# Placement of the per-trip buffer-release waits in the TensorE and ScalarE loops (GNN, LSTM, both FFNs)

A Trainium2 kernel in raw Bass, reviewed for correctness before it was run.

## The reference

~~~python
import numpy as np
import jax
import jax.numpy as jnp
def _softmax(x, axis=-1):
    return jax.nn.softmax(x, axis=axis)
def _gelu(x):
    return jax.nn.gelu(x, approximate=True)
def _silu(x):
    return jax.nn.silu(x)
def _sigmoid(x):
    return jax.nn.sigmoid(x)
def _layernorm(x, axis=-1, eps=1e-05):
    m = jnp.mean(x, axis=axis, keepdims=True)
    v = jnp.var(x, axis=axis, keepdims=True)
    return (x - m) / jnp.sqrt(v + eps)
def _scatter_add(tgt, idx, src, axis=0):
    return tgt.at[idx].add(src)
def _segment_sum(src, seg, n):
    return jax.ops.segment_sum(src, seg, n)
kernel_name = 'mk_adj_ffn_d2_adj_r2_ccca41'
def setup_inputs(seed: int=0):
    np.random.seed(seed)
    _w = jnp.asarray
    def _rec_inputs():
        import jax
        import jax.numpy as jnp
        _gk = jax.random.key(seed)
        x = -0.000125 + 0.9999 * jax.random.normal(jax.random.fold_in(_gk, 1), (128, 64, 128), jnp.float32)
        _a = jax.random.bernoulli(jax.random.fold_in(_gk, 2), 0.125, (64, 64))
        _a = jnp.logical_or(_a, jnp.swapaxes(_a, -1, -2))
        _a = jnp.logical_or(_a, jnp.eye(64, dtype=bool))
        _af = _a.astype(jnp.float32)
        _af = _af * jax.random.uniform(jax.random.fold_in(_gk, 3), (64, 64), jnp.float32, 0.05, 0.000488281)
        adj = _af
        return (x, adj)
    x, adj = _rec_inputs()
    def _L0_gnn_setup():
        import jax, jax.numpy as jnp
        import numpy as np
        B, T, D, H = (64, 1024, 128, 128)
        MAX_SKIP = 4
        def _lstm_last(Wih, Whh, bih, bhh, xs):
            N, _, Hd = xs.shape
            bias = bih + bhh
            def step(carry, x_t):
                h, c = carry
                g = x_t @ Wih.T + h @ Whh.T + bias
                i, f, gg, o = jnp.split(g, 4, axis=-1)
                c = jax.nn.sigmoid(f) * c + jax.nn.sigmoid(i) * jnp.tanh(gg)
                h = jax.nn.sigmoid(o) * jnp.tanh(c)
                return ((h, c), None)
            init = (jnp.zeros((N, Hd), xs.dtype), jnp.zeros((N, Hd), xs.dtype))
            (h_last, _), _ = jax.lax.scan(step, init, jnp.swapaxes(xs, 0, 1))
            return h_last
        key = jax.random.key(seed)
        ks = jax.random.split(key, 8)
        s = 0.05
        x = jax.random.normal(ks[0], (B, T, D), jnp.float32)
        adj = jax.random.uniform(ks[1], (T, T), jnp.float32) / T
        Wg0 = jax.random.normal(ks[2], (D, H), jnp.float32) * s
        bg0 = jnp.zeros((H,), jnp.float32)
        Wg1 = jax.random.normal(ks[3], (H, H), jnp.float32) * s
        bg1 = jnp.zeros((H,), jnp.float32)
        Wih = jax.random.normal(ks[4], (MAX_SKIP, 4 * H, H), jnp.float32) * s
        Whh = jax.random.normal(ks[5], (MAX_SKIP, 4 * H, H), jnp.float32) * s
        bih = jax.random.normal(ks[6], (MAX_SKIP, 4 * H), jnp.float32) * s
        bhh = jax.random.normal(ks[7], (MAX_SKIP, 4 * H), jnp.float32) * s
        return dict(x=x, adj=adj, Wg0=Wg0, bg0=bg0, Wg1=Wg1, bg1=bg1, Wih=Wih, Whh=Whh, bih=bih, bhh=bhh)
    _L0_gnn_all = _L0_gnn_setup()
    _L0_gnn_in = {k: v for k, v in _L0_gnn_all.items() if k in ('Wg0', 'bg0', 'Wg1', 'bg1', 'Wih', 'Whh', 'bih', 'bhh')}
    del _L0_gnn_all
    def _L0_ffn_setup():
        import jax, jax.numpy as jnp
        import numpy as np
        B, K, D = (256, 16, 128)
        E = 32
        H = int(D * 0.25)
        key = jax.random.key(seed)
        ks = jax.random.split(key, 7)
        d_rs = D ** (-0.5)
        h_rs = H ** (-0.5)
        x = jax.random.normal(ks[0], (B, K, D), dtype=jnp.float32)
        router_w = jax.random.uniform(ks[1], (E, D), jnp.float32, -d_rs, d_rs)
        router_b = jax.random.uniform(ks[2], (E,), jnp.float32, -d_rs, d_rs)
        W1 = jax.random.uniform(ks[3], (E, D, H), jnp.float32, -h_rs, h_rs)
        b1 = jax.random.uniform(ks[4], (E, H), jnp.float32, -h_rs, h_rs)
        W2 = jax.random.uniform(ks[5], (E, H, D), jnp.float32, -d_rs, d_rs)
        b2 = jax.random.uniform(ks[6], (E, D), jnp.float32, -d_rs, d_rs)
        return {'x': x, 'router_w': router_w, 'router_b': router_b, 'W1': W1, 'b1': b1, 'W2': W2, 'b2': b2}
    _L0_ffn_all = _L0_ffn_setup()
    _L0_ffn_in = {k: v for k, v in _L0_ffn_all.items() if k in ('router_w', 'router_b', 'W1', 'b1', 'W2', 'b2')}
    del _L0_ffn_all
    def _L1_gnn_setup():
        import jax, jax.numpy as jnp
        import numpy as np
        B, N, D_IN, HID, D_OUT = (64, 512, 128, 128, 128)
        key = jax.random.key(seed)
        kf, ka, kw1, kw2 = jax.random.split(key, 4)
        features = jax.random.normal(kf, (B, N, D_IN), dtype=jnp.float32)
        A = jax.random.uniform(ka, (N, N), dtype=jnp.float32)
        A = 0.5 * (A + A.T)
        lim1 = float(np.sqrt(6.0 / (D_IN + HID)))
        lim2 = float(np.sqrt(6.0 / (HID + D_OUT)))
        W1 = jax.random.uniform(kw1, (D_IN, HID), minval=-lim1, maxval=lim1, dtype=jnp.float32)
        b1 = jnp.zeros((HID,), jnp.float32)
        W2 = jax.random.uniform(kw2, (HID, D_OUT), minval=-lim2, maxval=lim2, dtype=jnp.float32)
        b2 = jnp.zeros((D_OUT,), jnp.float32)
        return {'features': features, 'A': A, 'W1': W1, 'b1': b1, 'W2': W2, 'b2': b2}
    _L1_gnn_all = _L1_gnn_setup()
    _L1_gnn_in = {k: v for k, v in _L1_gnn_all.items() if k in ('W1', 'b1', 'W2', 'b2')}
    del _L1_gnn_all
    def _L1_ffn_setup():
        import jax, jax.numpy as jnp
        import numpy as np
        TOP_K = 2
        key = jax.random.key(seed)
        ks = jax.random.split(key, 4)
        B, L, D, H, E = (8, 2048, 128, 512, 8)
        s = 0.02
        return {'x': jax.random.normal(ks[0], (B, L, D), jnp.float32), 'Wg': jax.random.normal(ks[1], (D, E), jnp.float32) * s, 'bg': jnp.zeros((E,), jnp.float32), 'W1': jax.random.normal(ks[2], (E, D, H), jnp.float32) * s, 'b1': jnp.zeros((E, H), jnp.float32), 'W2': jax.random.normal(ks[3], (E, H, D), jnp.float32) * s, 'b2': jnp.zeros((E, D), jnp.float32)}
    _L1_ffn_all = _L1_ffn_setup()
    _L1_ffn_in = {k: v for k, v in _L1_ffn_all.items() if k in ('Wg', 'bg', 'W1', 'b1', 'W2', 'b2')}
    del _L1_ffn_all
    return {'x': x, 'adj': adj, 'L0_gnn_Wg0': _L0_gnn_in['Wg0'], 'L0_gnn_bg0': _L0_gnn_in['bg0'], 'L0_gnn_Wg1': _L0_gnn_in['Wg1'], 'L0_gnn_bg1': _L0_gnn_in['bg1'], 'L0_gnn_Wih': _L0_gnn_in['Wih'], 'L0_gnn_Whh': _L0_gnn_in['Whh'], 'L0_gnn_bih': _L0_gnn_in['bih'], 'L0_gnn_bhh': _L0_gnn_in['bhh'], 'L0_ffn_router_w': _L0_ffn_in['router_w'], 'L0_ffn_router_b': _L0_ffn_in['router_b'], 'L0_ffn_W1': _L0_ffn_in['W1'], 'L0_ffn_b1': _L0_ffn_in['b1'], 'L0_ffn_W2': _L0_ffn_in['W2'], 'L0_ffn_b2': _L0_ffn_in['b2'], 'L1_gnn_W1': _L1_gnn_in['W1'], 'L1_gnn_b1': _L1_gnn_in['b1'], 'L1_gnn_W2': _L1_gnn_in['W2'], 'L1_gnn_b2': _L1_gnn_in['b2'], 'L1_ffn_Wg': _L1_ffn_in['Wg'], 'L1_ffn_bg': _L1_ffn_in['bg'], 'L1_ffn_W1': _L1_ffn_in['W1'], 'L1_ffn_b1': _L1_ffn_in['b1'], 'L1_ffn_W2': _L1_ffn_in['W2'], 'L1_ffn_b2': _L1_ffn_in['b2']}
def reference(x, adj, L0_gnn_Wg0, L0_gnn_bg0, L0_gnn_Wg1, L0_gnn_bg1, L0_gnn_Wih, L0_gnn_Whh, L0_gnn_bih, L0_gnn_bhh, L0_ffn_router_w, L0_ffn_router_b, L0_ffn_W1, L0_ffn_b1, L0_ffn_W2, L0_ffn_b2, L1_gnn_W1, L1_gnn_b1, L1_gnn_W2, L1_gnn_b2, L1_ffn_Wg, L1_ffn_bg, L1_ffn_W1, L1_ffn_b1, L1_ffn_W2, L1_ffn_b2):
    import jax
    import jax.numpy as jnp
    def _L0_gnn_ref(x, adj, Wg0, bg0, Wg1, bg1, Wih, Whh, bih, bhh):
        import jax, jax.numpy as jnp
        import numpy as np
        B, T, D, H = (64, 1024, 128, 128)
        MAX_SKIP = 4
        def _lstm_last(Wih, Whh, bih, bhh, xs):
            N, _, Hd = xs.shape
            bias = bih + bhh
            def step(carry, x_t):
                h, c = carry
                g = x_t @ Wih.T + h @ Whh.T + bias
                i, f, gg, o = jnp.split(g, 4, axis=-1)
                c = jax.nn.sigmoid(f) * c + jax.nn.sigmoid(i) * jnp.tanh(gg)
                h = jax.nn.sigmoid(o) * jnp.tanh(c)
                return ((h, c), None)
            init = (jnp.zeros((N, Hd), xs.dtype), jnp.zeros((N, Hd), xs.dtype))
            (h_last, _), _ = jax.lax.scan(step, init, jnp.swapaxes(xs, 0, 1))
            return h_last
        h = jax.nn.relu(jnp.einsum('ts,bsh->bth', adj, x @ Wg0 + bg0))
        h = jax.nn.relu(jnp.einsum('ts,bsh->bth', adj, h @ Wg1 + bg1))
        Bv, Tv, Hd = h.shape
        for p in range(1, MAX_SKIP + 1):
            nw = Tv // p
            wins = h[:, :nw * p, :].reshape(Bv * nw, p, Hd)
            last = _lstm_last(Wih[p - 1], Whh[p - 1], bih[p - 1], bhh[p - 1], wins)
            idx = jnp.arange(nw) * p + (p - 1)
            h = h.at[:, idx, :].set(last.reshape(Bv, nw, Hd))
        return h
    def _L0_ffn_ref(x, router_w, router_b, W1, b1, W2, b2):
        import jax, jax.numpy as jnp
        import numpy as np
        B, K, D = (256, 16, 128)
        E = 32
        H = int(D * 0.25)
        xf = x.reshape(-1, D)
        logits = xf @ router_w.T + router_b
        idx = jnp.argmax(logits, axis=-1)
        w1t = jnp.take(W1, idx, axis=0)
        h = jnp.einsum('nd,ndh->nh', xf, w1t) + jnp.take(b1, idx, axis=0)
        h = jax.nn.relu(h)
        w2t = jnp.take(W2, idx, axis=0)
        out = jnp.einsum('nh,nhd->nd', h, w2t) + jnp.take(b2, idx, axis=0)
        out = jax.nn.relu(out)
        return out.reshape(x.shape)
    def _L1_gnn_ref(features, A, W1, b1, W2, b2):
        import jax, jax.numpy as jnp
        import numpy as np
        B, N, D_IN, HID, D_OUT = (64, 512, 128, 128, 128)
        deg = jnp.sum(A, axis=0) + jnp.sum(A, axis=1) - jnp.diagonal(A)
        d_inv_sqrt = jnp.where(deg > 0, jax.lax.rsqrt(deg), 0.0)
        L = jnp.diag(deg) - A
        L_norm = d_inv_sqrt[:, None] * L * d_inv_sqrt[None, :]
        _, U = jnp.linalg.eigh(L_norm)
        agg = jnp.einsum('mn,bnd->bmd', U.T, features)
        h = jax.nn.relu(agg @ W1 + b1)
        out = h @ W2 + b2
        return jnp.einsum('nm,bmd->bnd', U, out)
    def _L1_ffn_ref(x, Wg, bg, W1, b1, W2, b2):
        import jax, jax.numpy as jnp
        import numpy as np
        TOP_K = 2
        B, L, D = x.shape
        E = W1.shape[0]
        xf = x.reshape(-1, D)
        gate_logits = xf @ Wg + bg
        top_w, top_i = jax.lax.top_k(gate_logits, TOP_K)
        top_w = jax.nn.softmax(top_w, axis=-1)
        w_dense = jnp.sum(jax.nn.one_hot(top_i, E, dtype=xf.dtype) * top_w[..., None], axis=1)
        out = jnp.zeros_like(xf)
        for e in range(E):
            h = jax.nn.gelu(xf @ W1[e] + b1[e], approximate=False)
            out = out + w_dense[:, e:e + 1] * (h @ W2[e] + b2[e])
        return out.reshape(B, L, D)
    x = x + _L0_gnn_ref(_layernorm(x, axis=-1), adj, L0_gnn_Wg0, L0_gnn_bg0, L0_gnn_Wg1, L0_gnn_bg1, L0_gnn_Wih, L0_gnn_Whh, L0_gnn_bih, L0_gnn_bhh)
    x = x + _L0_ffn_ref(_layernorm(x, axis=-1), L0_ffn_router_w, L0_ffn_router_b, L0_ffn_W1, L0_ffn_b1, L0_ffn_W2, L0_ffn_b2)
    x = x + _L1_gnn_ref(_layernorm(x, axis=-1), adj, L1_gnn_W1, L1_gnn_b1, L1_gnn_W2, L1_gnn_b2)
    x = x + _L1_ffn_ref(_layernorm(x, axis=-1), L1_ffn_Wg, L1_ffn_bg, L1_ffn_W1, L1_ffn_b1, L1_ffn_W2, L1_ffn_b2)
    return x
_drawn_inputs = setup_inputs
def setup_inputs(seed=0):
    import zlib
    import numpy as np
    out = dict(_drawn_inputs(seed))
    spreads = {'L0_gnn_bg0': (0.0, 0.8),
     'L0_gnn_bg1': (0.0, 0.748),
     'L1_gnn_b1': (0.0, 0.1),
     'L1_gnn_b2': (0.0, 0.1),
     'L1_ffn_bg': (0.0, 0.1),
     'L1_ffn_b1': (0.0, 0.568),
     'L1_ffn_b2': (0.0, 0.1)}
    factors = {'L0_gnn_Wg0': 8.0,
     'L0_gnn_Wg1': 7.66,
     'L0_gnn_Wih': 3.815,
     'L0_gnn_Whh': 4.927,
     'L0_ffn_b1': 3.698}
    for name, (base, spread) in spreads.items():
        noise = np.random.default_rng([zlib.crc32(name.encode()), seed]).standard_normal(out[name].shape)
        drawn = base * np.exp(spread * noise) if base else spread * noise
        out[name] = jnp.asarray(drawn.astype(out[name].dtype))
    for name, factor in factors.items():
        out[name] = (out[name] * factor).astype(out[name].dtype)
    return out
~~~

## The kernel before

This version passed the check below.

Parts that the change does not touch are left out, as marked.

~~~python
from contextlib import ExitStack
import concourse.bass as bass
from concourse import mybir
F32 = mybir.dt.float32
BF16 = mybir.dt.bfloat16
ALU = mybir.AluOpType
ACT = mybir.ActivationFunctionType
AX = mybir.AxisListType
P = 128
D = 128
NODES = 64
BATCH = 128
TOK = BATCH * NODES
TILE = 512
NT = TOK // TILE
GROUP = 4
SKIPS = 4
E0, H0 = 32, 32
C0 = E0 * H0 // P
E1, H1 = 8, 512
C1 = H1 // P
EPS = 1e-5
SHIFTS = 48
PASSES = 5
LEAF = 16
LEAF_SWEEPS = 48
BIG = 2.0 ** 100
# ... lines 28 to 37 left out
def build(nc, xT, adj, adjT, wg, bg0, bg1, wihT, whhT, bih, bhh, rwT, rb, f0w1, f0b1, f0w2, f0b2,
          g1w, g1b1, g1b2, wgate, bgate, f1w1, f1b1, f1w2, f1b2, outT):
    with ExitStack() as ctx:
        def sb(name, shape, dt=F32):
            return ctx.enter_context(nc.sbuf_tensor(name, shape, dt))
        def sem(name):
            return ctx.enter_context(nc.semaphore(name))
        X = sb("X", [P, TOK])
        Hh = sb("Hh", [P, TOK])
        WG = sb("WG", [P, 2, D])
        BG = sb("BG", [P, 2, D])
        WIH = sb("WIH", [P, SKIPS, 4, D])
        WHH = sb("WHH", [P, SKIPS, 4, D])
        BL = sb("BL", [P, 2, SKIPS, 4])
        RW = sb("RW", [P, E0])
        RB = sb("RB", [P, E0])
# ... lines 54 to 60 left out
        WGATE = sb("WGATE", [P, E1])
        BGATE = sb("BGATE", [P, E1])
# ... lines 63 to 78 left out
        MIX_A = sb("MIX_A", [P, P])
        MIX_U = sb("MIX_U", [P, P])
        MIX_UT = sb("MIX_UT", [P, P])
        CX = sb("CX", [P, GROUP, TILE])
        SQ = sb("SQ", [P, GROUP, TILE])
        RS = sb("RS", [P, GROUP, TILE])
        NX = sb("NX", [P, GROUP, TILE])
        PS = ctx.enter_context(nc.psum_tensor("PS", [P, 8, TILE], F32))
        LG = sb("LG", [P, GROUP * 4, E0])
# ... lines 88 to 90 left out
        OHT = RS[0:E0, :, :]
        NOT0 = sb("NOT0", [E0, GROUP, TILE], BF16)
        ONE1 = sb("ONE1", [P, 2, GROUP * 4, E1])
        WD = sb("WD", [P, 2, GROUP * 4, E1])
        GW3 = sb("GW3", [P, GROUP * 4, E1, 3], BF16)
        WT3 = sb("WT3", [3 * E1, GROUP, TILE], BF16)
        WB, PR = SQ[:, 0:2, :], SQ[:, 2:4, :]
        BLS = sb("BLS", [P, SKIPS, 4])
        GT = (CX, SQ)
        CC, TC, HS = RS[:, 0:2, :], RS[:, 2:4, :], NX[:, 0:2, :]
# ... lines 101 to 103 left out
        ADJ = sb("ADJ", [NODES, NODES])
        ADJT = sb("ADJT", [NODES, NODES])
        mix_zero = sem("mix_zero")
        WLOADS = [
# ... lines 108 to 115 left out
        N_LOADS = len(WLOADS) + 2
        AQ = sb("AQ", [NODES, 2 * NODES])
        COL = sb("COL", [NODES, 2])
        RHS = sb("RHS", [NODES, NODES + 1])
        ROWS = sb("ROWS", [NODES, NODES + 1])
        sc = sb("sc", [NODES, 24])
        VC = sb("VC", [NODES, 4])
        ROWT = sb("ROWT", [NODES, 3, NODES])
        NE2 = sb("NE2", [NODES, 2, NODES])
        TMP = sb("TMP", [NODES, 2, NODES])
        XB = sb("XB", [NODES, NODES, SHIFTS])
        LAM = sb("LAM", [NODES, SHIFTS])
        REC = sb("REC", [NODES, SHIFTS])
        QQ = sb("QQ", [NODES, 2 * NODES])
        RR = sb("RR", [NODES, 2 * NODES])
        ZZ = sb("ZZ", [NODES, 6, NODES])
        lf = sb("lf", [NODES, 24, LEAF + 1])
        UU = sb("UU", [NODES, 2, NODES])
# ... lines 134 to 139 left out
        N_CONST = 1
        S = {}
        LN = "mean cent sq var sd rec norm "
        for st, names in (("g0", LN + "y1 y1s m1 g y2 y2s m2 out"),
                          ("f0", "res " + LN + "lg lgs small oh ohT ohs hid act o fin out"),
                          ("g1", LN + "y1 y1s m1 g y2 y2s m2 out"),
                          ("f1", LN + "lg lgs small gap sig w3 wT wTs hid act wb wbs o prod out")):
            for n in names.split():
                S[st, n] = sem(f"{st}_{n}")
        L = {(p, n): sem(f"lstm{p}_{n}") for p in range(1, SKIPS + 1) for n in ("gate", "act", "fc", "ig", "c", "tc", "h")}
# ... lines 150 to 164 left out
        GATES = (0, 2, 1, 3)
        @block.sync
        def _(sp):
# ... lines 168 to 179 left out
            for m, (mix, u) in enumerate(((MIX_U, 0), (MIX_UT, 1))):
                for r in range(2):
                    blk = slice(r * NODES, (r + 1) * NODES)
                    sp.dma_start(mix[blk, blk], UU[:, u, :]).then_inc(mixes_ready, 16)
            with sp.Fori(0, NT) as t:
                sp.wait_ge(S["f1", "out"], t + 1)
                sp.dma_start(outT[:, tok(t)], X[:, tok(t)]).then_inc(stored, 16)
            sp.wait_ge(stored, 16 * NT)
        @block.gpsimd
        def _(pool):
# ... lines 190 to 225 left out
        def _(dve):
# ... lines 227 to 298 left out
            DR, ER, EP = ROWT[:, 0, :], ROWT[:, 1, :], ROWT[:, 2, :]
# ... lines 300 to 345 left out
            GM, EQ = ZZ[:, 0, :], ZZ[:, 1, :]
# ... lines 347 to 355 left out
            CD, CU, ZD, ZU = (ZZ[:, k, :] for k in (2, 3, 4, 5))
# ... lines 357 to 469 left out
            ch(v.tensor_scalar(s(1), s(1), 0.5, None, ALU.is_gt))
            def choose(out, a, b, flag):
                ch(v.tensor_tensor(s(2), a, b, ALU.subtract))
                ch(v.scalar_tensor_tensor(out, s(2), flag, b, ALU.mult, ALU.add))
            choose(s(12), s(8), s(10), s(1))
            choose(s(13), s(9), s(11), s(1))
            ch(v.tensor_scalar(s(14), ZD[:, 0:1], 0.0, 0.5, ALU.is_gt, ALU.subtract))
            ch(v.tensor_tensor(s(14), s(14), s(19), ALU.mult))
            choose(s(15), s(12), s(14), s(13))
            choose(s(16), s(20), s(15), s(21))
            ask_pe(v.tensor_scalar(ZZ[:, 0, :], ZD, s(16), 2.0, ALU.mult, ALU.mult))
            ask_pe(v.tensor_copy(ZZ[:, 1, :], PS[0:NODES, 0, 0:NODES]))
            ch(v.tensor_copy(UU[:, :, :], PS[0:NODES, 1, 0:2 * NODES].rearrange("p (a b) -> p a b", a=2)))
            v.nop().then_inc(mixes_ready, 1)
            def at(st, n, g, u=0, per=1):
                dve.wait_ge(S[st, n], g * (GROUP * per) + u + 1)
            def whole(st, n, g):
                dve.wait_ge(S[st, n], g * GROUP + GROUP)
            def centre(st, g):
                for u in range(GROUP):
                    at(st, "mean", g, u)
                    v.tensor_tensor(CX[:, u, :], X[:, tok(g * GROUP + u)], PS[:, u, :], ALU.subtract)\
                     .then_inc(S[st, "cent"], 1)
            def normalise(st, g):
                for u in range(GROUP):
                    at(st, "sd", g, u)
                    v.reciprocal(RS[:, u, :], RS[:, u, :]).then_inc(S[st, "rec"], 1)
                for u in range(GROUP):
                    at(st, "rec", g, u)
                    v.tensor_tensor(NX[:, u, :], CX[:, u, :], RS[:, u, :], ALU.mult).then_inc(S[st, "norm"], 1)
            def blocks(x):
                return x.rearrange("p (q d) -> p q d", q=TILE // P)
            def row_bias(row):
                return row.unsqueeze(1).to_broadcast([P, TILE // P, D])
            dve.wait_ge(ld_w, 16 * N_LOADS)
            v.tensor_tensor(BLS[:, :, :], BL[:, 0, :, :], BL[:, 1, :, :], ALU.add).then_inc(bl_sum, 1)
            with dve.Fori(0, NT // GROUP) as g:
                centre("g0", g)
                normalise("g0", g)
                for k, (src, dst) in enumerate((("y1", "y1s"), ("y2", "y2s"))):
                    for u in range(GROUP):
                        at("g0", src, g, u)
                        v.tensor_tensor(blocks(SQ[:, u, :]), blocks(PS[:, u, :]), row_bias(BG[:, k, :]), ALU.add)\
                         .then_inc(S["g0", dst], 1)
            for p in range(1, SKIPS + 1):
                windows, batches, pairs = plan(p)
                cols = windows * batches
                with dve.Fori(0, pairs) as i:
                    for t in range(p):
                        for u in range(2):
                            n = i * (2 * p) + (2 * t + u)
                            gate = lambda k: GT[u][:, k, 0:cols]
                            c, tc = CC[:, u, 0:cols], TC[:, u, 0:cols]
                            if t == 0:
                                dve.wait_ge(L[p, "act"], n + 1)
                                v.tensor_tensor(c, gate(0), gate(2), ALU.mult).then_inc(L[p, "c"], 1)
                            else:
                                dve.wait_ge(L[p, "act"], n + 1)
                                v.tensor_tensor(c, c, gate(1), ALU.mult).then_inc(L[p, "fc"], 1)
                                v.tensor_tensor(gate(0), gate(0), gate(2), ALU.mult).then_inc(L[p, "fc"], 1)
                                dve.wait_ge(L[p, "fc"], i * (4 * (p - 1)) + 4 * (t - 1) + 2 * u + 2)
                                v.tensor_tensor(c, c, gate(0), ALU.add).then_inc(L[p, "c"], 1)
                        for u in range(2):
                            n = i * (2 * p) + (2 * t + u)
                            dve.wait_ge(L[p, "tc"], n + 1)
                            h = window(p, i * 2 + u, p - 1) if t == p - 1 else wide(HS[:, u, :], p)
                            v.tensor_tensor(h, wide(GT[u][:, 3, :], p), wide(TC[:, u, :], p), ALU.mult)\
                             .then_inc(L[p, "h"], 1)
            def first_of(eq, one, width, peak, source, small):
                iota = iota_e[:, 0:width].unsqueeze(1).to_broadcast([P, GROUP * 4, width])
                def spread(x):
                    return x.unsqueeze(2).to_broadcast([P, GROUP * 4, width])
                small(v.tensor_reduce(M16[:, peak, :], source, AX.X, ALU.max))
                small(v.tensor_tensor(eq, source, spread(M16[:, peak, :]), ALU.is_ge))
                small(v.tensor_tensor(eq, eq, iota, ALU.mult))
                small(v.tensor_reduce(M16[:, 5, :], eq, AX.X, ALU.min))
                small(v.tensor_tensor(one, spread(M16[:, 5, :]), iota, ALU.is_equal))
            with dve.Fori(0, NT // GROUP) as g:
                dve.sem_clear(S["f0", "small"])
                for u in range(GROUP):
                    t = g * GROUP + u
                    v.tensor_tensor(X[:, tok(t)], X[:, tok(t)], Hh[:, tok(t)], ALU.add).then_inc(S["f0", "res"], 1)
                centre("f0", g)
                normalise("f0", g)
                for u in range(GROUP):
                    at("f0", "lg", g, u)
                    v.tensor_tensor(LG[:, 4 * u:4 * u + 4, :], PS[:, u, 0:4 * E0].rearrange("p (q e) -> p q e", q=4),
                                    RB[:, :].unsqueeze(1).to_broadcast([P, 4, E0]), ALU.add)\
                     .then_inc(S["f0", "lgs"], 1)
                whole("f0", "lgs", g)
                first_of(EQ0[:, :, :], ONE0[:, :, :], E0, 0, LG[:, :, :], Chain(dve, S["f0", "small"]))
                v.nop().then_inc(S["f0", "oh"], 1)
                for u in range(GROUP):
                    at("f0", "ohT", g, u)
                    v.tensor_copy(OHT[:, u, :], PS[0:E0, 4 + u, :]).then_inc(S["f0", "ohs"], 1)
                    v.tensor_scalar(NOT0[:, u, :], PS[0:E0, 4 + u, :], -1.0, 1.0, ALU.mult, ALU.add)\
                     .then_inc(S["f0", "ohs"], 1)
                for u in range(GROUP):
                    t = g * GROUP + u
                    at("f0", "fin", g, u)
                    v.scalar_tensor_tensor(X[:, tok(t)], PS[:, 4 + u, :], 0.0, X[:, tok(t)], ALU.max, ALU.add)\
                     .then_inc(S["f0", "out"], 1)
            with dve.Fori(0, NT // GROUP) as g:
                centre("g1", g)
                normalise("g1", g)
                for u in range(GROUP):
                    at("g1", "y1", g, u)
                    v.tensor_copy(SQ[:, u, :], PS[:, u, :]).then_inc(S["g1", "y1s"], 1)
                for u in range(GROUP):
                    at("g1", "y2", g, u)
                    v.tensor_tensor(blocks(SQ[:, u, :]), blocks(PS[:, u, :]), row_bias(G1B2[:, :]), ALU.add)\
                     .then_inc(S["g1", "y2s"], 1)
                for u in range(GROUP):
                    t = g * GROUP + u
                    at("g1", "m2", g, u)
                    v.tensor_tensor(X[:, tok(t)], X[:, tok(t)], PS[:, 4 + u, :], ALU.add).then_inc(S["g1", "out"], 1)
            dve.wait_ge(S["g1", "out"], NT)
            with dve.Fori(0, NT // GROUP) as g:
                dve.sem_clear(S["f1", "small"])
                centre("f1", g)
                normalise("f1", g)
                lg = LG[:, :, 0:E1]
                for u in range(GROUP):
                    at("f1", "lg", g, u)
                    v.tensor_tensor(lg[:, 4 * u:4 * u + 4, :], PS[:, u, 0:4 * E1].rearrange("p (q e) -> p q e", q=4),
                                    BGATE[:, :].unsqueeze(1).to_broadcast([P, 4, E1]), ALU.add)\
                     .then_inc(S["f1", "lgs"], 1)
                whole("f1", "lgs", g)
                small = Chain(dve, S["f1", "small"])
                one, two = ONE1[:, 0, :, :], ONE1[:, 1, :, :]
                first_of(EQ0[:, :, 0:E1], one, E1, 0, lg, small)
                small(v.scalar_tensor_tensor(lg, one, -3e38, lg, ALU.mult, ALU.add))
                first_of(EQ0[:, :, 0:E1], two, E1, 1, lg, small)
                v.tensor_tensor(M16[:, 2, :], M16[:, 0, :], M16[:, 1, :], ALU.subtract).then_inc(S["f1", "gap"], 1)
                dve.wait_ge(S["f1", "sig"], g * 2 + 2)
                for k in range(2):
                    small(v.tensor_tensor(WD[:, k, :, :], ONE1[:, k, :, :],
                                          M16[:, 3 + k, :].unsqueeze(2).to_broadcast([P, GROUP * 4, E1]), ALU.mult))
                wd, rest = WD[:, 0, :, :], WD[:, 1, :, :]
                small(v.tensor_tensor(wd, wd, rest, ALU.add))
                small(v.tensor_copy(GW3[:, :, :, 0], wd))
                small(v.tensor_tensor(rest, wd, GW3[:, :, :, 0], ALU.subtract))
                small(v.tensor_copy(GW3[:, :, :, 1], rest))
                small(v.tensor_tensor(rest, rest, GW3[:, :, :, 1], ALU.subtract))
                v.tensor_copy(GW3[:, :, :, 2], rest).then_inc(S["f1", "w3"], 1)
                for u in range(GROUP):
                    at("f1", "wT", g, u)
                    v.tensor_copy(WT3[:, u, :], PS[0:3 * E1, 4 + u, :]).then_inc(S["f1", "wTs"], 1)
                for u in range(GROUP):
                    t = g * GROUP + u
                    for e in range(E1):
                        k = u * E1 + e
                        at("f1", "o", g, k, E1)
                        at("f1", "wbs", g, k, E1)
                        v.scalar_tensor_tensor(PR[:, e % 2, :], PS[:, 6 + e % 2, :], B21[:, e:e + 1], WB[:, e % 2, :],
                                               ALU.add, ALU.mult).then_inc(S["f1", "prod"], 1)
                        at("f1", "prod", g, k, E1)
                        last = v.tensor_tensor(X[:, tok(t)], X[:, tok(t)], PR[:, e % 2, :], ALU.add)
                        if e == E1 - 1:
                            last.then_inc(S["f1", "out"], 1)
        @block.scalar
        def _(act):
            a = nc.scalar.activation
            for n in range(1 + NODES - 2 + 1):
                act.wait_ge(eig_sq, n + 1)
                x, out = ((3, 4) if n in (0, NODES - 1) else (8, 9))
                a(sc[:, out:out + 1], sc[:, x:x + 1], ACT.Sqrt).then_inc(eig_act, 1)
            with act.Fori(0, LEAF_SWEEPS) as i:
                act.wait_ge(leaf_sq, i + 1)
                a(sc[:, 9:10], sc[:, 6:7], ACT.Sqrt).then_inc(leaf_rt, 1)
            def at(st, n, g, u=0, per=1):
                act.wait_ge(S[st, n], g * (GROUP * per) + u + 1)
            def squares(st, g):
                for u in range(GROUP):
                    at(st, "cent", g, u)
                    a(SQ[:, u, :], CX[:, u, :], ACT.Square).then_inc(S[st, "sq"], 1)
            def deviations(st, g):
                for u in range(GROUP):
                    at(st, "var", g, u)
                    a(RS[:, u, :], PS[:, 4 + u, :], ACT.Sqrt, bias=eps_c[:, 0:1]).then_inc(S[st, "sd"], 1)
            with act.Fori(0, NT // GROUP) as g:
                squares("g0", g)
                deviations("g0", g)
                for u in range(GROUP):
                    at("g0", "m1", g, u)
                    a(RS[:, u, :], PS[:, 4 + u, :], ACT.Relu).then_inc(S["g0", "g"], 1)
                for u in range(GROUP):
                    at("g0", "m2", g, u)
                    a(Hh[:, tok(g * GROUP + u)], PS[:, 4 + u, :], ACT.Relu).then_inc(S["g0", "out"], 1)
            act.wait_ge(bl_sum, 1)
            for p in range(1, SKIPS + 1):
                windows, batches, pairs = plan(p)
                cols = windows * batches
                with act.Fori(0, pairs) as i:
                    for t in range(p):
                        for u in range(2):
                            n = i * (2 * p) + (2 * t + u)
                            if t:
                                act.wait_ge(L[p, "h"], n - 1)
                            else:
                                act.wait_ge(L[p, "h"], i * (2 * p))
                            for m, k in enumerate(GATES):
                                if k == 1 and t == 0:
                                    continue
                                per = i * (2 * (4 * p - 1)) + ((0 if t == 0 else 6 + 8 * (t - 1)) + u * (3 if t == 0 else 4))
                                act.wait_ge(L[p, "gate"], per + (m + 1 if t or m < 2 else m))
                                last = a(GT[u][:, k, 0:cols], PS[:, 4 * u + k, 0:cols], ACT.Tanh if k == 2 else ACT.Sigmoid,
                                         bias=BLS[:, p - 1, k:k + 1])
                            last.then_inc(L[p, "act"], 1)
                        for u in range(2):
                            n = i * (2 * p) + (2 * t + u)
                            act.wait_ge(L[p, "c"], n + 1)
                            a(TC[:, u, 0:cols], CC[:, u, 0:cols], ACT.Tanh).then_inc(L[p, "tc"], 1)
            with act.Fori(0, NT // GROUP) as g:
                squares("f0", g)
                deviations("f0", g)
                for k in range(GROUP * C0):
                    at("f0", "hid", g, k, C0)
                    if k >= 4:
                        at("f0", "o", g, k - 4, C0)
                    a(CX[:, k % 4, :], PS[:, k % 4, :], ACT.Relu, bias=B10[:, k % C0:k % C0 + 1])\
                        .then_inc(S["f0", "act"], 1)
            with act.Fori(0, NT // GROUP) as g:
                squares("g1", g)
                deviations("g1", g)
                for u in range(GROUP):
                    at("g1", "m1", g, u)
                    a(RS[:, u, :], PS[:, 4 + u, :], ACT.Relu, bias=G1B1[:, 0:1]).then_inc(S["g1", "g"], 1)
            with act.Fori(0, NT // GROUP) as g:
                squares("f1", g)
                deviations("f1", g)
                act.wait_ge(S["f1", "gap"], g + 1)
                a(M16[:, 3, :], M16[:, 2, :], ACT.Sigmoid).then_inc(S["f1", "sig"], 1)
                a(M16[:, 4, :], M16[:, 2, :], ACT.Sigmoid, scale=-1.0).then_inc(S["f1", "sig"], 1)
                for k in range(GROUP * E1 * C1):
                    ke, e, c = k // C1, (k // C1) % E1, k % C1
                    if c == 0:
                        at("f1", "wb", g, ke, E1)
                        if ke >= 2:
                            at("f1", "prod", g, ke - 2, E1)
                        a(WB[:, e % 2, :], PS[:, 4 + e % 2, :], ACT.Copy).then_inc(S["f1", "wbs"], 1)
                    at("f1", "hid", g, k, E1 * C1)
                    if ke >= 1:
                        at("f1", "o", g, ke - 1, E1)
                    a(CX[:, k % 4, :], PS[:, k % 4, :], ACT.Gelu, bias=B11[:, e, c:c + 1]).then_inc(S["f1", "act"], 1)
        @block.tensor
        def _(pe):
            mm = nc.tensor.matmul
            A, QT, I64 = AQ[:, 0:NODES], AQ[:, NODES:], ident[0:NODES, 0:NODES]
            sq = [NODES, NODES]
            n = [0]
            def asked():
                n[0] += 1
                pe.wait_ge(eig_req, n[0])
            asked()
            mm(PS[0:NODES, 0, 0:NODES], ones[0:NODES, 0:NODES], TMP[:, 1, :], start=True, stop=True).then_inc(eig_pe, 1)
            for _ in range(NODES - 2):
                asked()
                mm(PS[0:NODES, 0, 0:NODES + 1], COL[:, 0:1].broadcast_to(sq), RHS[:, :], start=True, stop=True)\
                    .then_inc(eig_pe, 1)
                asked()
                mm(PS[0:NODES, 1, 0:2 * NODES], VC[:, 0:1].broadcast_to(sq), AQ[:, :], start=True, stop=True)
                mm(PS[0:NODES, 1, 2 * NODES:2 * NODES + 1], A, VC[:, 0:1], start=True, stop=True).then_inc(eig_pe, 1)
            asked()
            mm(PS[0:NODES, 0, 0:3 * NODES], ones[0:NODES, 0:NODES], ROWT[:, :, :], start=True, stop=True)\
                .then_inc(eig_pe, 1)
            asked()
            mm(PS[0:NODES, 0, 0:NODES], VC[:, 3:4].broadcast_to(sq), I64, start=True, stop=True).then_inc(eig_pe, 1)
            asked()
            mm(PS[0:NODES, 0, 0:NODES], ZZ[:, 0, :], I64, start=True, stop=True).then_inc(eig_pe, 1)
            asked()
            mm(PS[0:NODES, 1, 0:NODES], QT, ZZ[:, 1, :], start=True, stop=True)
            mm(PS[0:NODES, 1, NODES:2 * NODES], ZZ[:, 1, :], QT, start=True, stop=True).then_inc(eig_pe, 1)
            def at(st, n, g, u=0, per=1):
                pe.wait_ge(S[st, n], g * (GROUP * per) + u + 1)
            def moments(st, g):
                for u in range(GROUP):
                    mm(PS[:, u, :], mean_w[:, :], X[:, tok(g * GROUP + u)], start=True, stop=True)\
                        .then_inc(S[st, "mean"], 1)
                for u in range(GROUP):
                    at(st, "sq", g, u)
                    mm(PS[:, 4 + u, :], mean_w[:, :], SQ[:, u, :], start=True, stop=True).then_inc(S[st, "var"], 1)
            def by_tokens(st, g, src, ready, weight, bank, made):
                for u in range(GROUP):
                    at(st, ready, g, u)
                    for q in range(TILE // P):
                        last = mm(PS[:, bank + u, q * P:(q + 1) * P], src[:, u, q * P:(q + 1) * P], weight,
                                  start=True, stop=True)
                    last.then_inc(S[st, made], 1)
            def gnn(st, weights, mixes):
                with pe.Fori(0, NT // GROUP) as g:
                    pe.wait_ge(S[st, "out"], g * GROUP)
                    moments(st, g)
                    by_tokens(st, g, NX, "norm", weights[:, 0, :], 0, "y1")
                    by_tokens(st, g, SQ, "y1s", mixes[0][:, :], 4, "m1")
                    by_tokens(st, g, RS, "g", weights[:, 1, :], 0, "y2")
                    by_tokens(st, g, SQ, "y2s", mixes[1][:, :], 4, "m2")
            pe.wait_ge(mixes_ready, 1)
            pe.wait_ge(ld_x, 64)
            pe.wait_ge(ld_w, 16 * N_LOADS)
            gnn("g0", WG, (MIX_A, MIX_A))
            pe.wait_ge(S["g0", "out"], NT)
            for p in range(1, SKIPS + 1):
                windows, batches, pairs = plan(p)
                if p > 1:
                    pe.wait_ge(L[p - 1, "h"], 2 * (p - 1) * plan(p - 1)[2])
                with pe.Fori(0, pairs) as i:
                    for t in range(p):
                        for u in range(2):
                            n = i * (2 * p) + (2 * t + u)
                            gates = [k for k in GATES if t or k != 1]
                            if t:
                                pe.wait_ge(L[p, "act"], n - 1)
                            else:
                                pe.wait_ge(L[p, "act"], i * (2 * p))
                            for k in gates:
                                ins = mm(wide(PS[:, 4 * u + k, :], p), WIH[:, p - 1, k, :], window(p, i * 2 + u, t),
                                         start=True, stop=(t == 0))
                                if t == 0:
                                    ins.then_inc(L[p, "gate"], 1)
                            if t:
                                pe.wait_ge(L[p, "h"], n - 1)
                                for k in gates:
                                    mm(wide(PS[:, 4 * u + k, :], p), WHH[:, p - 1, k, :], wide(HS[:, u, :], p),
                                       start=False, stop=True).then_inc(L[p, "gate"], 1)
            pe.wait_ge(L[SKIPS, "h"], 2 * SKIPS * plan(SKIPS)[2])
            with pe.Fori(0, NT // GROUP) as g:
                pe.wait_ge(S["f0", "out"], g * GROUP)
                pe.wait_ge(S["f0", "res"], g * GROUP + GROUP)
                moments("f0", g)
                for u in range(GROUP):
                    at("f0", "norm", g, u)
                    for q in range(TILE // P):
                        last = mm(PS[:, u, q * E0:(q + 1) * E0], NX[:, u, q * P:(q + 1) * P], RW[:, :],
                                  start=True, stop=True)
                    last.then_inc(S["f0", "lg"], 1)
                pe.wait_ge(S["f0", "oh"], g + 1)
                for u in range(GROUP):
                    for q in range(TILE // P):
                        last = mm(PS[0:E0, 4 + u, q * P:(q + 1) * P], ONE0[:, 4 * u + q, :], ident[:, :],
                                  start=True, stop=True)
                    last.then_inc(S["f0", "ohT"], 1)
                pe.wait_ge(S["f0", "ohs"], g * (2 * GROUP) + 2 * GROUP)
                LAG = 2
                for k in range(GROUP * C0 + LAG):
                    if k < GROUP * C0:
                        u, c = k // C0, k % C0
                        if k >= 4:
                            at("f0", "act", g, k - 4, C0)
                        mm(PS[:, k % 4, :], W10[:, c, :], NX[:, u, :], start=True, stop=False)
                        mm(PS[:, k % 4, :], neg_sel[:, c, :], NOT0[:, u, :], start=False, stop=True)\
                            .then_inc(S["f0", "hid"], 1)
                    if k >= LAG:
                        j = k - LAG
                        u, c = j // C0, j % C0
                        at("f0", "act", g, j, C0)
                        mm(PS[:, 4 + u, :], W20[:, c, :], CX[:, j % 4, :], start=(c == 0), stop=False)\
                            .then_inc(S["f0", "o"], 1)
                        if c == C0 - 1:
                            mm(PS[:, 4 + u, :], B20[:, :], OHT[:, u, :], start=False, stop=True)\
                                .then_inc(S["f0", "fin"], 1)
            pe.wait_ge(mixes_ready, 1 + 4 * 16)
            pe.wait_ge(S["f0", "out"], NT)
            gnn("g1", G1W, (MIX_U, MIX_UT))
            pe.wait_ge(S["g1", "out"], NT)
            with pe.Fori(0, NT // GROUP) as g:
                pe.wait_ge(S["f1", "out"], g * GROUP)
                moments("f1", g)
                for u in range(GROUP):
                    at("f1", "norm", g, u)
                    for q in range(TILE // P):
                        last = mm(PS[:, u, q * E1:(q + 1) * E1], NX[:, u, q * P:(q + 1) * P], WGATE[:, :],
                                  start=True, stop=True)
                    last.then_inc(S["f1", "lg"], 1)
                pe.wait_ge(S["f1", "w3"], g + 1)
                for u in range(GROUP):
                    for q in range(TILE // P):
                        last = mm(PS[0:3 * E1, 4 + u, q * P:(q + 1) * P],
                                  GW3[:, 4 * u + q, :, :].rearrange("p e k -> p (e k)"), ident_b[:, :],
                                  start=True, stop=True)
                    last.then_inc(S["f1", "wT"], 1)
                pe.wait_ge(S["f1", "wTs"], g * GROUP + GROUP)
                LAG = 3
                for k in range(GROUP * E1 * C1 + LAG):
                    if k < GROUP * E1 * C1:
                        ke, u, e, c = k // C1, k // C1 // E1, (k // C1) % E1, k % C1
                        if c == 0:
                            if ke >= 2:
                                at("f1", "wbs", g, ke - 2, E1)
                            mm(PS[:, 4 + e % 2, :], sel1[:, e, :], WT3[:, u, :], start=True, stop=True)\
                                .then_inc(S["f1", "wb"], 1)
                        if k >= 4:
                            at("f1", "act", g, k - 4, E1 * C1)
                        mm(PS[:, k % 4, :], W11[:, e, c * P:(c + 1) * P], NX[:, u, :], start=True, stop=True)\
                            .then_inc(S["f1", "hid"], 1)
                    if k >= LAG:
                        j = k - LAG
                        ke, u, e, c = j // C1, j // C1 // E1, (j // C1) % E1, j % C1
                        if c == 0 and ke >= 2:
                            at("f1", "prod", g, ke - 2, E1)
                        at("f1", "act", g, j, E1 * C1)
                        last = mm(PS[:, 6 + e % 2, :], W21[:, e, c, :], CX[:, j % 4, :], start=(c == 0), stop=(c == C1 - 1))
                        if c == C1 - 1:
                            last.then_inc(S["f1", "o"], 1)
def kernel(x, adj, L0_gnn_Wg0, L0_gnn_bg0, L0_gnn_Wg1, L0_gnn_bg1, L0_gnn_Wih, L0_gnn_Whh, L0_gnn_bih, L0_gnn_bhh,
           L0_ffn_router_w, L0_ffn_router_b, L0_ffn_W1, L0_ffn_b1, L0_ffn_W2, L0_ffn_b2, L1_gnn_W1, L1_gnn_b1,
           L1_gnn_W2, L1_gnn_b2, L1_ffn_Wg, L1_ffn_bg, L1_ffn_W1, L1_ffn_b1, L1_ffn_W2, L1_ffn_b2):
    import numpy as np
    import concourse.bacc as bacc
    from concourse.bass_utils import run_bass_kernel_spmd
    def n(a):
        return np.asarray(a)
    def lstm_w(w):
        return n(w).transpose(2, 0, 1).reshape(D, SKIPS, 4, D)
    def lstm_b(b):
        return n(b).reshape(SKIPS, 4, D).transpose(2, 0, 1)
    arrays = dict(
        xT=n(x).reshape(TOK, D).T, adj=n(adj), adjT=n(adj).T,
        wg=np.stack([n(L0_gnn_Wg0), n(L0_gnn_Wg1)], axis=1), bg0=n(L0_gnn_bg0), bg1=n(L0_gnn_bg1),
        wihT=lstm_w(L0_gnn_Wih), whhT=lstm_w(L0_gnn_Whh), bih=lstm_b(L0_gnn_bih), bhh=lstm_b(L0_gnn_bhh),
        rwT=n(L0_ffn_router_w).T, rb=n(L0_ffn_router_b),
        f0w1=n(L0_ffn_W1).transpose(1, 0, 2).reshape(D, C0, P),
        f0b1=n(L0_ffn_b1).reshape(C0, P).T,
        f0w2=n(L0_ffn_W2).reshape(C0, P, D).transpose(1, 0, 2), f0b2=n(L0_ffn_b2),
        g1w=np.stack([n(L1_gnn_W1), n(L1_gnn_W2)], axis=1), g1b1=n(L1_gnn_b1).reshape(D, 1), g1b2=n(L1_gnn_b2),
        wgate=n(L1_ffn_Wg), bgate=n(L1_ffn_bg),
        f1w1=n(L1_ffn_W1).transpose(1, 0, 2), f1b1=n(L1_ffn_b1).reshape(E1, C1, P).transpose(2, 0, 1),
        f1w2=n(L1_ffn_W2).reshape(E1, C1, P, D).transpose(2, 0, 1, 3), f1b2=n(L1_ffn_b2).T,
    )
    arrays = {k: np.ascontiguousarray(a) for k, a in arrays.items()}
    nc = bacc.Bacc("TRN2", target_bir_lowering=False, num_devices=1)
    args = [nc.dram_tensor(k, a.shape, mybir.dt.from_np(a.dtype), kind="ExternalInput").ap()
            for k, a in arrays.items()]
    args.append(nc.dram_tensor("outT", (D, TOK), F32, kind="ExternalOutput").ap())
    build(nc, *args)
    r = run_bass_kernel_spmd(nc, [arrays], core_ids=[0])
    return np.ascontiguousarray(r.results[0]["outT"].T).reshape(BATCH, NODES, D)
~~~

## The change

Each TensorE loop, and the ScalarE LSTM loop, used to open a trip by waiting for the consumer of the previous trip, and several loops were followed by a separate wait on the full count. The change places the wait at the end of the trip, on that same trip's count. One wait then protects both the next trip and the code after the loop, so the zero-valued first-trip waits and the separate waits after the loops can go.

~~~diff
--- before.py
+++ after.py
@@ -665,10 +665,8 @@
                         for u in range(2):
                             n = i * (2 * p) + (2 * t + u)
                             if t:
                                 act.wait_ge(L[p, "h"], n - 1)
-                            else:
-                                act.wait_ge(L[p, "h"], i * (2 * p))
                             for m, k in enumerate(GATES):
                                 if k == 1 and t == 0:
                                     continue
                                 per = i * (2 * (4 * p - 1)) + ((0 if t == 0 else 6 + 8 * (t - 1)) + u * (3 if t == 0 else 4))
@@ -679,8 +677,9 @@
                         for u in range(2):
                             n = i * (2 * p) + (2 * t + u)
                             act.wait_ge(L[p, "c"], n + 1)
                             a(TC[:, u, 0:cols], CC[:, u, 0:cols], ACT.Tanh).then_inc(L[p, "tc"], 1)
+                    act.wait_ge(L[p, "h"], i * (2 * p) + 2 * p)
             with act.Fori(0, NT // GROUP) as g:
                 squares("f0", g)
                 deviations("f0", g)
                 for k in range(GROUP * C0):
@@ -757,19 +756,18 @@
                                   start=True, stop=True)
                     last.then_inc(S[st, made], 1)
             def gnn(st, weights, mixes):
                 with pe.Fori(0, NT // GROUP) as g:
-                    pe.wait_ge(S[st, "out"], g * GROUP)
                     moments(st, g)
                     by_tokens(st, g, NX, "norm", weights[:, 0, :], 0, "y1")
                     by_tokens(st, g, SQ, "y1s", mixes[0][:, :], 4, "m1")
                     by_tokens(st, g, RS, "g", weights[:, 1, :], 0, "y2")
                     by_tokens(st, g, SQ, "y2s", mixes[1][:, :], 4, "m2")
+                    at(st, "out", g, GROUP - 1)
             pe.wait_ge(mixes_ready, 1)
             pe.wait_ge(ld_x, 64)
             pe.wait_ge(ld_w, 16 * N_LOADS)
             gnn("g0", WG, (MIX_A, MIX_A))
-            pe.wait_ge(S["g0", "out"], NT)
             for p in range(1, SKIPS + 1):
                 windows, batches, pairs = plan(p)
                 if p > 1:
                     pe.wait_ge(L[p - 1, "h"], 2 * (p - 1) * plan(p - 1)[2])
@@ -779,10 +777,8 @@
                             n = i * (2 * p) + (2 * t + u)
                             gates = [k for k in GATES if t or k != 1]
                             if t:
                                 pe.wait_ge(L[p, "act"], n - 1)
-                            else:
-                                pe.wait_ge(L[p, "act"], i * (2 * p))
                             for k in gates:
                                 ins = mm(wide(PS[:, 4 * u + k, :], p), WIH[:, p - 1, k, :], window(p, i * 2 + u, t),
                                          start=True, stop=(t == 0))
                                 if t == 0:
@@ -791,11 +787,11 @@
                                 pe.wait_ge(L[p, "h"], n - 1)
                                 for k in gates:
                                     mm(wide(PS[:, 4 * u + k, :], p), WHH[:, p - 1, k, :], wide(HS[:, u, :], p),
                                        start=False, stop=True).then_inc(L[p, "gate"], 1)
+                    pe.wait_ge(L[p, "act"], i * (2 * p) + 2 * p)
             pe.wait_ge(L[SKIPS, "h"], 2 * SKIPS * plan(SKIPS)[2])
             with pe.Fori(0, NT // GROUP) as g:
-                pe.wait_ge(S["f0", "out"], g * GROUP)
                 pe.wait_ge(S["f0", "res"], g * GROUP + GROUP)
                 moments("f0", g)
                 for u in range(GROUP):
                     at("f0", "norm", g, u)
@@ -827,14 +823,12 @@
                             .then_inc(S["f0", "o"], 1)
                         if c == C0 - 1:
                             mm(PS[:, 4 + u, :], B20[:, :], OHT[:, u, :], start=False, stop=True)\
                                 .then_inc(S["f0", "fin"], 1)
+                at("f0", "out", g, GROUP - 1)
             pe.wait_ge(mixes_ready, 1 + 4 * 16)
-            pe.wait_ge(S["f0", "out"], NT)
             gnn("g1", G1W, (MIX_U, MIX_UT))
-            pe.wait_ge(S["g1", "out"], NT)
             with pe.Fori(0, NT // GROUP) as g:
-                pe.wait_ge(S["f1", "out"], g * GROUP)
                 moments("f1", g)
                 for u in range(GROUP):
                     at("f1", "norm", g, u)
                     for q in range(TILE // P):
@@ -870,8 +864,9 @@
                         at("f1", "act", g, j, E1 * C1)
                         last = mm(PS[:, 6 + e % 2, :], W21[:, e, c, :], CX[:, j % 4, :], start=(c == 0), stop=(c == C1 - 1))
                         if c == C1 - 1:
                             last.then_inc(S["f1", "o"], 1)
+                at("f1", "out", g, GROUP - 1)
 def kernel(x, adj, L0_gnn_Wg0, L0_gnn_bg0, L0_gnn_Wg1, L0_gnn_bg1, L0_gnn_Wih, L0_gnn_Whh, L0_gnn_bih, L0_gnn_bhh,
            L0_ffn_router_w, L0_ffn_router_b, L0_ffn_W1, L0_ffn_b1, L0_ffn_W2, L0_ffn_b2, L1_gnn_W1, L1_gnn_b1,
            L1_gnn_W2, L1_gnn_b2, L1_ffn_Wg, L1_ffn_bg, L1_ffn_W1, L1_ffn_b1, L1_ffn_W2, L1_ffn_b2):
     import numpy as np
~~~

## The check

The check is the build for the chip, then a run in the instruction-level simulator with its race detector on. The run must end, and the outputs must be finite and agree with the reference within bounds. The ways it can end:

A. it passes
B. a data race: two accesses to the same memory (SBUF, PSUM or DRAM) that nothing orders, a PSUM bank conflict among them
C. a semaphore race: a wait that different increments can meet, or an increment or clear that is not ordered with a wait and can change what the wait sees
D. deadlock or hang: instructions wait on each other for ever, whether the build finds the cycle, the simulator stops, or the run times out
E. NaN or inf turns up in an output or on the way
F. wrong values: finite, but they differ from the reference by more than the check allows
G. a read of memory that was never written or still holds another tile's data, or an access out of bounds
H. the build refuses the kernel: no space, an operand or instruction that the hardware rules do not allow, or a check of the builder such as low-precision accumulation
I. the chip stops the program with an error

## The review, before the run

Only waits move; no operand, shape, increment or arithmetic changes. The question is whether each removed wait has an equal that executes before the same successor.

**GNN loops (`g0`, `g1`), PE.** The old wait at the start of trip g was `S[st,"out"] >= 4g`. The new one at the end of trip g-1 is `at(st, "out", g, GROUP - 1)`, which is 4(g-1)+3+1 = 4g. With NT = 16 and four trips, the last trip waits for 16. That equals the removed `pe.wait_ge(S["g0", "out"], NT)` and its `g1` twin. `out` is raised once per u, by ScalarE for `g0` and by VectorE for `g1`, so it reaches 4g+4 in trip g. Both depend only on `m2`, which PE has already issued, so there is no cycle.

**LSTM, PE.** PSUM banks `4*u + k` are written by PE and read by ScalarE. The old start wait was `act >= i*2p`; the new end wait is `act >= i*2p + 2p`, the same value one trip earlier. ScalarE raises `act` once per (t, u), so 2p per trip. For p = 1 that is 2, 4, 6 and so on; for p = 4 it is 8, 16 and so on. The first trip of a new p is covered by the kept `pe.wait_ge(L[p - 1, "h"], ...)`, and for p = 1 by the last `g0` trip. Inside a trip the waits for t > 0 are untouched.

**LSTM, ScalarE.** GT is written by ScalarE and read by VectorE up to the `h` product. The old start wait was `h >= i*2p`; the new end wait is `h >= i*2p + 2p`. VectorE raises `h` 2p times per trip, and those products need only `tc`, which ScalarE issued before the wait, so it can be met. On the last trip the count is 2p·pairs, which exists: PE waits for the same total. The extra final wait only strengthens the order into p + 1 and into `f0`, where CX and SQ are reused.

**`f0`, PE.** The end wait reaches 16 on the last trip, replacing the wait after `mixes_ready`. The `res` wait at the start remains, and VectorE reaches it only after the previous trip's `out` in program order. ScalarE's reads of banks 0–3 precede `o`, `fin` and `out`, so `g1`'s moments may overwrite them.

**`f1`, PE.** `out` is raised only at `e == E1 - 1`, so four per trip. The end wait uses the default `per=1`, giving 4g+4. `per=E1` would have hung, but it is not used. The first trip is covered by the last `g1` trip. VectorE keeps its own `g1` wait.

**Semaphore races.** Every moved wait is on a semaphore raised by one engine only, in order, and never cleared. The only `sem_clear` calls visible are on `small`, which no moved wait uses. `mixes_ready`, with its mixed increments, keeps its waits.

**Scope and build.** The new lines are indented inside their `Fori` bodies, and `at` in the tensor block binds to `pe`. ScalarE already uses `i*2p + 2p` for its last `c` wait, and PE trades one register expression for another. All moved waits are `wait_ge` on the same engine, so they hold back everything that engine issues next, including the next trip.

**Numerics, uninitialised reads and bounds.** These are unchanged from the version that passed.

The place of least trust is the wait as the last instruction before a loop's back edge, above all in the LSTM loops. No visible loop ended in a bare wait before. If the builder handled that form badly, it would show as a build refusal or a race. Nothing in the code suggests it.

Chances: A 94%, B 1.5%, C 1%, D 1%, E 0.3%, F 0.5%, G 0.2%, H 1.3%, I 0.2%.

Forecast: A.

## The result

The version passed the check.

## Which parts matter

Each of these was run through the same check:

- the change without its part at lines 683 to 761 (from `with act.Fori(0, NT // GROUP) as g:`) of the kernel before: failed with a data race ("RaceCondition: Single-core race (core 0) / WRITE(CX) without proper synchronization with prior op READ(CX) which is DVE instruction #8731, but this WRITE is only synchronized with DVE instructions through #8730. / Prior Instruction I-5015 : DVE TensorTensor out=[dt.float32@Hh_set:R[DVE_tmp_5020][[8192, 128], [1, 512]]] in=[dt.float32@CX_set+1536:[[2048, 128], [1, 512]], dt.float32@RS_set+1024:[[2048, 128], [1, 512]]] op=AluOpType.mult  update:S[lstm1_h]++1")
- the change without its part at lines 771 to 784 (from `pe.wait_ge(S["g0", "out"], NT)`) of the kernel before: passed the check
- the change without its part at lines 831 to 874 (from `pe.wait_ge(mixes_ready, 1 + 4 * 16)`) of the kernel before: passed the check

## Why

The change holds because each removed wait with a nonzero threshold has a twin on the same engine with the same threshold, placed at the end of the trip before it, and that twin sits in front of everything the old wait protected.

**ScalarE LSTM loop.** This is the one place where a run shows that the moved wait is essential. `GT = (CX, SQ)` is written by ScalarE and last read in a trip by VectorE's product of `wide(GT[u][:, 3, :], p)` and `wide(TC[:, u, :], p)`, which raises `L[p, "h"]`. VectorE raises it 2p times per trip, so `act.wait_ge(L[p, "h"], i * (2 * p) + 2 * p)` passes only after both final products of that trip. For p = 1 the thresholds are 2, 4, 6 and so on.

The run without lines 683 to 761 drops that end wait while the old start wait stays deleted. It also puts back the opening wait in `gnn`, which can only add order. It failed with a data race on CX.

The message fits the code. The reader takes `CX_set+1536`, which is slice 3 of CX, so gate 3 for u = 0. It also takes `RS_set+1024`, which is `TC[:, 0, :]`, and it raises `lstm1_h`. In the p = 1 loop only ScalarE writes CX; for t > 0 VectorE also writes `gate(0)`.

ScalarE's latest evidence about VectorE is then `act.wait_ge(L[p, "c"], n + 1)`, and the two `c` products stand just before the `h` products in VectorE's code. PE's wait does not help, because it is on `act`, which ScalarE raises itself. A new p is gated by `pe.wait_ge(L[p - 1, "h"], ...)`, so the race lies between two trips of p = 1. The message does not say which two. An end wait written as `i * (2 * p)` would be one trip short and, by the same reasoning, leave the same gap (not run).

**PE LSTM loop.** PSUM banks `4 * u + k` are read by ScalarE, and the new `pe.wait_ge(L[p, "act"], i * (2 * p) + 2 * p)` covers the reads for both u of the last t. The run without lines 771 to 784 keeps the old start wait and the old wait after `g0` beside the new ones, and passed. That shows the old lines do no harm, not that the new one is needed. For p = 1 no other visible PE wait covers these banks between trips, so dropping both should race (not run).

**`f0`.** The run without lines 831 to 874 leaves this loop with neither an opening nor a closing wait on `out`, and keeps the waits after the loop. It passed. `pe.wait_ge(S["f0", "res"], g * GROUP + GROUP)` already orders the trips, since VectorE issues a trip's `res` after the previous trip's `out`. The closing wait can therefore matter only for what follows the loop, where its last value, 16, replaces `pe.wait_ge(S["f0", "out"], NT)`. What happens without either is not run.

**GNN loops and `f1`.** `at(st, "out", g, GROUP - 1)` means 4g + 4, which is 16 on the last trip and, for `g0` and `g1`, equals the removed waits on NT. In `f1`, `out` is raised only at `e == E1 - 1`, so the default `per=1` is right. With `per=E1`, trip 1 would wait for 36 when at most 8 can have been raised, and PE would hang (not run).

The evidence does not settle whether the closing waits in `g0`, `g1` and `f1` are needed between trips. In the GNN loops, `y2s`, `cent` and `sq` seem to order the banks already. It also does not show whether the move saves time.

## On a chip

No chip run is shown, so speed and behaviour on hardware stay open. If a PSUM order were missing there, the Trainium skill, "PSUM — Partial Sum Buffer", says that two engines accessing one bank and quadrant at the same time raise a collision error and can return wrong data.

## The review in hindsight

The forecast was right. The deciding step was pairing each deleted threshold with its new twin in numbers: "The old start wait was `h >= i*2p`; the new end wait is `h >= i*2p + 2p`", with 2p increments per trip.

On `f0` the review noted that "VectorE reaches it only after the previous trip's `out` in program order". The run without lines 831 to 874 bears that out.

One real weakness is that, apart from `f0`, the review treated the moved waits alike and did not ask which had a second line behind them. It put its least trust in "the wait as the last instruction before a loop's back edge", out of worry about the builder. It did name the LSTM loops, but the better reason was in the code: for p = 1, ScalarE's other waits reach only `c` and `gate`, and nothing else orders the `h` product's read of CX before the next trip's activations. That was the line whose removal raced.

## What to carry to other kernels

When a buffer-release wait moves from the start of a trip to its end, check that the new count equals the old count of the next trip, that the waiting engine has already issued all the work that count depends on, and that the last trip's value covers the code after the loop. Then ask of each wait what else would order the same two accesses: here `res` stood behind the `f0` wait, while nothing stood behind ScalarE's wait on `h`. A wait by another engine helps only if its chain passes through the last reader, or through a later compute instruction or drain of that reader's engine, as `res` does in `f0`; PE's wait on `act` did not.
